# A change to a kernel

A Trainium2 kernel in Tile for eight cores. Each change is traced through the code before it is run; then its result is given, and at the end why.

## The inputs

From the reference program:

~~~python
kernel_name = 'mk_adaln_d2_jaxref_r8_4b4669'
~~~

The reference program's inputs, by name, type and shape, before any split over the cores:

~~~text
L0_attn_x: bfloat16 [16, 256, 128]
L0_attn_w_q: bfloat16 [128, 1024]
L0_attn_w_kv: bfloat16 [128, 1024]
L0_attn_w_o: bfloat16 [1024, 128]
L0_attn_k_weights: bfloat16 [1, 16, 1, 64]
L0_ffn_norm_weight: bfloat16 [128]
L0_ffn_router_w: bfloat16 [8, 128]
L0_ffn_router_b: bfloat16 [8]
L0_ffn_fc1_w: bfloat16 [8, 512, 128]
L0_ffn_fc1_b: bfloat16 [8, 512]
L0_ffn_fc2_w: bfloat16 [8, 128, 512]
L0_ffn_fc2_b: bfloat16 [8, 128]
L0_c: bfloat16 [16, 128]
L0_wmod: bfloat16 [128, 768]
L1_attn_Wq: bfloat16 [8, 16, 128, 64]
L1_attn_bq: bfloat16 [8, 16, 64]
L1_attn_Wk: bfloat16 [8, 16, 128, 64]
L1_attn_bk: bfloat16 [8, 16, 64]
L1_attn_Wv: bfloat16 [8, 16, 128, 64]
L1_attn_bv: bfloat16 [8, 16, 64]
L1_attn_Wo: bfloat16 [8, 1024, 128]
L1_attn_bo: bfloat16 [8, 128]
L1_attn_ln1_s: bfloat16 [8, 128]
L1_attn_ln1_b: bfloat16 [8, 128]
L1_attn_W1: bfloat16 [8, 128, 512]
L1_attn_b1: bfloat16 [8, 512]
L1_attn_W2: bfloat16 [8, 512, 128]
L1_attn_b2: bfloat16 [8, 128]
L1_attn_ln2_s: bfloat16 [8, 128]
L1_attn_ln2_b: bfloat16 [8, 128]
L1_ffn_Wg: bfloat16 [128, 8]
L1_ffn_We: bfloat16 [8, 128, 128]
L1_ffn_be: bfloat16 [8, 128]
L1_c: bfloat16 [16, 128]
L1_wmod: bfloat16 [128, 768]
~~~

## The kernel

This version passes the check below.

~~~python
from concourse import mybir
import concourse.bass as bass
from concourse.kernels.custom_comms.mesh import tile_mesh_allgather_device, tile_mesh_alltoall_device
dt = mybir.dt
AF = mybir.ActivationFunctionType
OP = mybir.AluOpType
AX = mybir.AxisListType
BF = dt.bfloat16
F32 = dt.float32
GROUPS = [list(range(8))]
ALLAX = ("core_a", "core_b", "hbm")
NL = 8
TW = 16777216.0
LNTW = 16.635532333438686
def input_shard_spec():
    return {
        "L0_attn_x": (ALLAX, None, None),
        "L0_c": (ALLAX, None),
        "L1_c": (ALLAX, None),
    }
def kernel(tc, ins, outs):
    nc = tc.nc
    V, S, G, T, D = nc.vector, nc.scalar, nc.gpsimd, nc.tensor, nc.sync
    from contextlib import ExitStack
    with ExitStack() as es:
        es.enter_context(nc.allow_low_precision(reason="bf16 kernel"))
        cp = es.enter_context(tc.sbuf_pool(name="const", bufs=1))
        wtp = es.enter_context(tc.sbuf_pool(name="wts", bufs=3))
        pp = es.enter_context(tc.psum_pool(name="psum", bufs=1))
        l0 = ExitStack()
        lp = l0.enter_context(tc.sbuf_pool(name="l0c", bufs=1))
        wp = l0.enter_context(tc.sbuf_pool(name="l0w", bufs=2))
        def big(name="big"):
            return pp.tile([128, 1024], F32, name=name, tag="big", bufs=3)
        def sm(shape, dtype=F32, name="sm"):
            return pp.tile(shape, dtype, name=name, tag="sm", bufs=2)
        ident = cp.tile([128, 128], BF, name="ident")
        G.memset(ident[:], 0.0)
        G.affine_select(out=ident[:], in_=ident[:], compare_op=OP.not_equal, fill=1.0, base=0,
                        pattern=[[-1, 128]], channel_multiplier=1)
        identf = cp.tile([128, 128], F32, name="identf")
        G.tensor_copy(out=identf[:], in_=ident[:])
        NEG = -1.0e9
        maskq4 = lp.tile([128, 4, 128], BF, name="maskq4")
        G.memset(maskq4[:], 0.0)
        G.affine_select(out=maskq4[:], in_=maskq4[:], compare_op=OP.is_ge, fill=NEG, base=0,
                        pattern=[[0, 4], [-1, 128]], channel_multiplier=1)
        maskT4 = lp.tile([128, 4, 128], BF, name="maskT4")
        G.memset(maskT4[:], 0.0)
        G.affine_select(out=maskT4[:], in_=maskT4[:], compare_op=OP.is_ge, fill=NEG, base=0,
                        pattern=[[0, 4], [1, 128]], channel_multiplier=-1)
        sel = lp.tile([128, 16, 128], BF, name="sel")
        G.memset(sel[:], 0.0)
        G.affine_select(out=sel[:], in_=sel[:], compare_op=OP.not_equal, fill=1.0, base=0,
                        pattern=[[-1, 16], [0, 128]], channel_multiplier=1)
        ones = cp.tile([128, 512], BF, name="ones")
        V.memset(ones[:], 1.0)
        mones = cp.tile([128, 128], BF, name="mones")
        V.memset(mones[:], -1.0)
        kbias = cp.tile([128, 1], F32, name="kbias")
        V.memset(kbias[:], LNTW - 1.0)
        nhalf = cp.tile([128, 8], F32, name="nhalf")
        V.memset(nhalf[:], -0.5)
        iota = lp.tile([128, 15], F32, name="iota")
        for j in range(15):
            V.memset(iota[:, j:j + 1], float(j + 1))
        x0 = lp.tile([128, 4, 128], BF, name="x0")
        D.dma_start(out=x0[:], in_=ins["L0_attn_x"][:, :, :].rearrange("b (t p) d -> p (b t) d", p=128))
        vr = lp.tile([128, 128], BF, name="vr")
        V.memset(vr[:], 0.0)
        D.dma_start(out=vr[64:66, :], in_=ins["L0_c"][:, :])
        D.dma_start(out=vr[66:68, :], in_=ins["L1_c"][:, :])
        D.dma_start(out=vr[68:76, :], in_=ins["L0_attn_k_weights"][:, :, :, :].rearrange("a h b v -> (a h b v)").rearrange("(j p) -> j p", p=128))
        D.dma_start(out=vr[0:64, :], in_=ins["L1_attn_bv"][:, :, :].rearrange("l h k -> (l h k)").rearrange("(j p) -> j p", p=128))
        D.dma_start(out=vr[76:84, :], in_=ins["L0_ffn_router_w"][:, :])
        D.dma_start(out=vr[84:116, :], in_=ins["L0_ffn_fc1_b"][:, :].rearrange("e (c p) -> (e c) p", p=128))
        D.dma_start(out=vr[116:117, :], in_=ins["L0_ffn_norm_weight"][:].unsqueeze(0))
        wmod = lp.tile([128, 2, 768], BF, name="wmod")
        for l in range(2):
            D.dma_start(out=wmod[:, l, :], in_=ins["L%d_wmod" % l][:, :])
        wq0 = lp.tile([128, 1024], BF, name="wq0")
        D.dma_start(out=wq0[:], in_=ins["L0_attn_w_q"][:, :])
        wkv0 = lp.tile([128, 1024], BF, name="wkv0")
        D.dma_start(out=wkv0[:], in_=ins["L0_attn_w_kv"][:, :])
        wo0 = lp.tile([128, 8, 128], BF, name="wo0")
        D.dma_start(out=wo0[:], in_=ins["L0_attn_w_o"][:, :].rearrange("(j p) d -> p j d", p=128))
        fc1n = wp.tile([128, 8, 4, 128], BF, name="fc1n", tag="PT0")
        D.dma_start(out=fc1n[:], in_=ins["L0_ffn_fc1_w"][:, :, :].rearrange("e (c p) h -> p e c h", p=128))
        fc2n = wp.tile([128, 8, 512], BF, name="fc2n", tag="PT0")
        D.dma_start(out=fc2n[:], in_=ins["L0_ffn_fc2_w"][:, :, :].rearrange("e h f -> h e f"))
        fb2 = lp.tile([1, 8, 128], BF, name="fb2")
        D.dma_start(out=fb2[:], in_=ins["L0_ffn_fc2_b"][:, :].unsqueeze(0))
        rb = lp.tile([1, 8], BF, name="rb")
        D.dma_start(out=rb[:], in_=ins["L0_ffn_router_b"][:].unsqueeze(0))
        pvr = sm([128, 128], BF, name="pvr")
        T.transpose(pvr[:], vr[:], ident[:])
        vec = cp.tile([128, 128], F32, name="vec")
        V.tensor_copy(out=vec[:], in_=pvr[:])
        rwT = vec[:, 76:84]
        nw = vec[:, 116:117]
        bv = vec[:, 0:64].rearrange("p (l j) -> p l j", j=8)
        fb1 = vec[:, 84:116].rearrange("p (e c) -> p e c", c=4)
        cT = vec[:, 64:68]
        Wq, Wk, Wv, Wo, W1, W2 = [], [], [], [], [], []
        rw = cp.tile([97, NL, 1024], BF, name="rw")
        G.memset(rw[0:2, :, :], TW)
        G.memset(rw[32:34, :, :], TW)
        D.dma_start(out=rw[0:1, :, :], in_=ins["L1_attn_bk"][:, :, :].rearrange("l h k -> l (h k)").unsqueeze(0))
        D.dma_start(out=rw[32:33, :, :], in_=ins["L1_attn_bq"][:, :, :].rearrange("l h k -> l (h k)").unsqueeze(0))
        V.tensor_scalar(out=rw[0:1, :, :], in0=rw[0:1, :, :], scalar1=TW, scalar2=None, op0=OP.mult)
        V.tensor_scalar(out=rw[32:33, :, :], in0=rw[32:33, :, :], scalar1=TW, scalar2=None, op0=OP.mult)
        D.dma_start(out=rw[64:65, :, 0:512], in_=ins["L1_attn_b1"][:, :].unsqueeze(0))
        D.dma_start(out=rw[96:97, :, 0:128], in_=ins["L1_attn_bo"][:, :].unsqueeze(0))
        D.dma_start(out=rw[96:97, :, 128:256], in_=ins["L1_attn_b2"][:, :].unsqueeze(0))
        lnv = {}
        for nm in ("ln1_s", "ln1_b", "ln2_s", "ln2_b"):
            t_ = cp.tile([128, NL, 128], BF, name=nm)
            D.dma_start(out=t_[:], in_=ins["L1_attn_" + nm][:, :].partition_broadcast(128))
            lnv[nm] = t_
        for l in range(NL):
            a = wtp.tile([128, 1024], BF, name="Wk")
            D.dma_start(out=a[:].rearrange("p (h k) -> p h k", h=16), in_=ins["L1_attn_Wk"][l].rearrange("h d k -> d h k"))
            Wk.append(a)
            a = wtp.tile([128, 1024], BF, name="Wq")
            D.dma_start(out=a[:].rearrange("p (h k) -> p h k", h=16), in_=ins["L1_attn_Wq"][l].rearrange("h d k -> d h k"))
            Wq.append(a)
            a = wtp.tile([128, 1024], BF, name="Wv")
            D.dma_start(out=a[:].rearrange("p (h k) -> p h k", h=16), in_=ins["L1_attn_Wv"][l].rearrange("h d k -> d h k"))
            Wv.append(a)
            a = wtp.tile([128, 8, 128], BF, name="Wo")
            D.dma_start(out=a[:], in_=ins["L1_attn_Wo"][l].rearrange("(j p) d -> p j d", p=128))
            Wo.append(a)
            a = wtp.tile([128, 512], BF, name="W1")
            D.dma_start(out=a[:], in_=ins["L1_attn_W1"][l])
            W1.append(a)
            a = wtp.tile([128, 4, 128], BF, name="W2")
            D.dma_start(out=a[:], in_=ins["L1_attn_W2"][l].rearrange("(j p) d -> p j d", p=128))
            W2.append(a)
        Wg = cp.tile([128, 8], BF, name="Wg")
        D.dma_start(out=Wg[:], in_=ins["L1_ffn_Wg"][:, :])
        We = cp.tile([128, 8, 128], BF, name="We")
        D.dma_start(out=We[:], in_=ins["L1_ffn_We"][:, :, :].rearrange("e d h -> d e h"))
        berow = cp.tile([1, 8, 128], BF, name="berow")
        D.dma_start(out=berow[:], in_=ins["L1_ffn_be"][:, :].unsqueeze(0))
        silu = lp.tile([128, 4], F32, name="silu")
        S.activation(silu[:], cT, AF.Silu)
        shi = lp.tile([128, 4], BF, name="shi")
        V.tensor_copy(out=shi[:], in_=silu[:])
        slo = lp.tile([128, 4], BF, name="slo")
        V.tensor_tensor(out=slo[:], in0=silu[:], in1=shi[:], op=OP.subtract)
        shib = lp.tile([128, 4, 128], BF, name="shib")
        V.tensor_copy(out=shib[:], in_=shi[:].unsqueeze(2).to_broadcast([128, 4, 128]))
        slob = lp.tile([128, 4, 128], BF, name="slob")
        V.tensor_copy(out=slob[:], in_=slo[:].unsqueeze(2).to_broadcast([128, 4, 128]))
        psm = sm([128, 2, 6, 2], name="psm")
        for l in range(2):
            for j in range(6):
                T.matmul(psm[:, l, j, :], wmod[:, l, j * 128:(j + 1) * 128], shi[:, 2 * l:2 * l + 2], start=True, stop=False)
                T.matmul(psm[:, l, j, :], wmod[:, l, j * 128:(j + 1) * 128], slo[:, 2 * l:2 * l + 2], start=False, stop=True)
        modT = cp.tile([128, 2, 6, 2], F32, name="modT")
        V.tensor_copy(out=modT[:], in_=psm[:])
        for j in (1, 4):
            V.tensor_scalar(out=modT[:, :, j, :], in0=modT[:, :, j, :], scalar1=1.0, scalar2=None, op0=OP.add)
        modB = []
        for l in range(2):
            mb = cp.tile([128, 2, 6, 128], F32, name="modB%d" % l)
            for b in range(2):
                pb = big("modps")
                for lo_, hi_ in ((0, 512), (512, 768)):
                    T.matmul(pb[:, lo_:hi_], shib[:, 2 * l + b, :], wmod[:, l, lo_:hi_], start=True, stop=False)
                    T.matmul(pb[:, lo_:hi_], slob[:, 2 * l + b, :], wmod[:, l, lo_:hi_], start=False, stop=True)
                V.tensor_copy(out=mb[:, b, :, :].rearrange("p j d -> p (j d)"), in_=pb[:, 0:768])
            for j in (1, 4):
                V.tensor_scalar(out=mb[:, :, j, :], in0=mb[:, :, j, :], scalar1=1.0, scalar2=None, op0=OP.add)
            for j in (2, 5):
                sg = lp.tile([128, 2, 128], F32, name="sg")
                mg = lp.tile([128, 2, 128], F32, name="mg")
                V.tensor_scalar(out=sg[:], in0=mb[:, :, j, :], scalar1=0.0, scalar2=2.0, op0=OP.is_ge, op1=OP.mult)
                V.tensor_scalar(out=sg[:], in0=sg[:], scalar1=-1.0, scalar2=None, op0=OP.add)
                V.tensor_tensor(out=mg[:], in0=mb[:, :, j, :], in1=sg[:], op=OP.mult)
                V.scalar_tensor_tensor(mb[:, :, j, :], mg[:], 0.25, sg[:], op0=OP.max, op1=OP.mult)
            modB.append(mb)
        fc1T = lp.tile([128, 8, 512], BF, name="fc1T")
        fc2T = lp.tile([128, 8, 4, 128], BF, name="fc2T")
        def fc_transposes(e):
            p1 = sm([128, 1024], BF, name="fct")
            for c in range(4):
                T.transpose(p1[:, c * 128:(c + 1) * 128], fc1n[:, e, c, :], ident[:])
                T.transpose(p1[:, 512 + c * 128:512 + (c + 1) * 128], fc2n[:, e, c * 128:(c + 1) * 128], ident[:])
            nc.any.tensor_copy(out=fc1T[:, e, :], in_=p1[:, 0:512])
            nc.any.tensor_copy(out=fc2T[:, e, :, :].rearrange("p c h -> p (c h)"), in_=p1[:, 512:1024])
        for e in range(8):
            fc_transposes(e)
        def ln_stats(src, n, eps, name):
            st = wp.tile([128, n, 6], F32, name=name + "st")
            mv = wp.tile([128, n, 2], F32, name=name + "mv")
            rs = wp.tile([128, n], F32, name=name + "rs")
            for i in range(n):
                V.bn_stats(out=st[:, i, :], in_=src[i])
                V.bn_aggr(out=mv[:, i, :], in_=st[:, i, :])
            G.tensor_scalar(out=rs[:], in0=mv[:, :, 1], scalar1=float(eps), scalar2=None, op0=OP.add)
            G.tensor_tensor(out=rs[:], in0=rs[:], in1=nhalf[:, 0:n], op=OP.pow)
            return mv, rs
        mv, rs = ln_stats([x0[:, i, :] for i in range(4)], 4, 1e-5, "l0a")
        xh = lp.tile([128, 4, 128], BF, name="xh")
        for i in range(4):
            V.tensor_scalar(out=xh[:, i, :], in0=x0[:, i, :], scalar1=mv[:, i, 0:1], scalar2=rs[:, i:i + 1], op0=OP.subtract, op1=OP.mult)
        pst = sm([128, 512], BF, name="pst")
        for i in range(4):
            T.transpose(pst[:, i * 128:(i + 1) * 128], xh[:, i, :], ident[:])
        hT = lp.tile([128, 512], BF, name="hT")
        for b in range(2):
            V.tensor_scalar(out=hT[:, b * 256:(b + 1) * 256], in0=pst[:, b * 256:(b + 1) * 256],
                            scalar1=modT[:, 0, 1, b:b + 1], scalar2=modT[:, 0, 0, b:b + 1], op0=OP.mult, op1=OP.add)
        qT = lp.tile([128, 8, 512], BF, name="qT", tag="qT")
        kT = lp.tile([128, 8, 512], BF, name="kT")
        kvt = lp.tile([128, 4, 1024], BF, name="kvt")
        kws = cp.tile([128, 8], F32, name="kws")
        V.tensor_scalar(out=kws[:], in0=vec[:, 68:76], scalar1=1.0, scalar2=None, op0=OP.add)
        for jj in range(4):
            pq = big("pq")
            for u in range(2):
                j = jj * 2 + u
                T.matmul(pq[:, u * 512:(u + 1) * 512], wq0[:, j * 128:(j + 1) * 128], hT[:], start=True, stop=True)
            S.activation(qT[:, 2 * jj:2 * jj + 2, :].rearrange("p a n -> p (a n)"), pq[:], AF.Copy)
            pk = big("pk")
            for u in range(2):
                j = jj * 2 + u
                T.matmul(pk[:, u * 512:(u + 1) * 512], wkv0[:, j * 128:(j + 1) * 128], hT[:], start=True, stop=True)
                V.tensor_scalar(out=kT[:, j, :], in0=pk[:, u * 512:(u + 1) * 512], scalar1=kws[:, j:j + 1], scalar2=None, op0=OP.mult)
        for i in range(4):
            pv = big("pv")
            for u in range(2):
                T.matmul(pv[:, u * 512:(u + 1) * 512], hT[:, i * 128:(i + 1) * 128], wkv0[:, u * 512:(u + 1) * 512], start=True, stop=True)
            S.activation(kvt[:, i, :], pv[:], AF.Copy)
        negm = lp.tile([128, 4, 16], BF, name="negm")
        negmT = lp.tile([128, 4, 128], BF, name="negmT")
        G.memset(negmT[:], 0.0)
        x1 = lp.tile([128, 4, 128], F32, name="x1")
        SC = 1.0 / (128.0 ** 0.5)
        BLK = [(0, 0, True), (1, 1, True), (1, 0, False)]
        for b in range(2):
            o = b * 256
            nm2 = wp.tile([128, 3, 16], F32, name="nm2")
            for bl, (qt, kt, msk) in enumerate(BLK):
                for hg in range(2):
                    p1 = big("lg").rearrange("p (a u k) -> p a u k", a=2, u=4)
                    if msk:
                        for a in range(2):
                            T.matmul(p1[:, a, :, :], ident[:], maskq4[:], start=True, stop=False)
                    for u in range(4):
                        for a in range(2):
                            r = slice(a * 64, a * 64 + 64)
                            T.matmul(p1[:, a, u, :], qT[r, hg * 4 + u, o + qt * 128:o + qt * 128 + 128],
                                     kT[r, hg * 4 + u, o + kt * 128:o + kt * 128 + 128], start=not msk, stop=(not msk) or u == 3)
                    V.tensor_reduce(out=nm2[:, bl, hg * 8:(hg + 1) * 8], in_=p1.rearrange("p a u k -> p (a u) k"), axis=AX.X, op=OP.max, negate=True)
            V.tensor_copy(out=negm[:, 2 * b, :], in_=nm2[:, 0, :])
            V.tensor_tensor(out=negm[:, 2 * b + 1, :], in0=nm2[:, 1, :], in1=nm2[:, 2, :], op=OP.min)
            pmt = sm([16, 2, 128], BF, name="pmt")
            for t in range(2):
                T.transpose(pmt[:, t, :], negm[:, 2 * b + t, :], ident[:])
            V.tensor_copy(out=negmT[0:16, 2 * b:2 * b + 2, :], in_=pmt[:])
            PT = wp.tile([128, 3, 16, 128], BF, name="PT", tag="PT0")
            for bl, (qt, kt, msk) in enumerate(BLK):
                for hg in range(2):
                    p2 = big("lt").rearrange("p (a u k) -> p a u k", a=2, u=4)
                    for a in range(2):
                        if msk:
                            T.matmul(p2[:, a, :, :], ident[:], maskT4[:], start=True, stop=False)
                        for u in range(4):
                            T.matmul(p2[:, a, u, :], sel[:, hg * 8 + a * 4 + u, :], negmT[:, 2 * b + qt, :], start=(not msk) and u == 0, stop=False)
                    for u in range(4):
                        for a in range(2):
                            r = slice(a * 64, a * 64 + 64)
                            T.matmul(p2[:, a, u, :], kT[r, hg * 4 + u, o + kt * 128:o + kt * 128 + 128],
                                     qT[r, hg * 4 + u, o + qt * 128:o + qt * 128 + 128], start=False, stop=u == 3)
                    S.activation(PT[:, bl, hg * 8:(hg + 1) * 8, :].rearrange("p h q -> p (h q)"), p2.rearrange("p a u k -> p (a u k)"), AF.Exp, scale=SC)
            for t in range(2):
                py = big("py")
                pz = sm([128, 16], name="pz")
                for h in range(16):
                    ch = (h // 8) * 8 + (h % 2) * 4 + (h % 8) // 2
                    srcs = [(PT[:, 0, ch, :], 2 * b)] if t == 0 else [(PT[:, 2, ch, :], 2 * b), (PT[:, 1, ch, :], 2 * b + 1)]
                    for n_, (l_, ti) in enumerate(srcs):
                        st, sp = n_ == 0, n_ == len(srcs) - 1
                        T.matmul(py[:, h * 64:(h + 1) * 64], l_, kvt[:, ti, h * 64:(h + 1) * 64], start=st, stop=sp)
                        T.matmul(pz[:, h:h + 1], l_, ones[:, 0:1], start=st, stop=sp)
                ri = wp.tile([128, 16], F32, name="ri")
                V.reciprocal(out=ri[:], in_=pz[:])
                yt = wp.tile([128, 16, 64], BF, name="yt")
                V.tensor_tensor(out=yt[:], in0=py[:].rearrange("p (h v) -> p h v", v=64), in1=ri[:].unsqueeze(2).to_broadcast([128, 16, 64]), op=OP.mult)
                pyT = sm([128, 1024], BF, name="pyT")
                for j in range(8):
                    T.transpose(pyT[:, j * 128:(j + 1) * 128], yt[:, 2 * j:2 * j + 2, :].rearrange("p h v -> p (h v)"), ident[:])
                yT = wp.tile([128, 8, 128], BF, name="yT")
                S.activation(yT[:].rearrange("p j n -> p (j n)"), pyT[:], AF.Copy)
                po = sm([128, 128], name="po")
                for j in range(8):
                    T.matmul(po[:], yT[:, j, :], wo0[:, j, :], start=j == 0, stop=j == 7)
                i = 2 * b + t
                V.tensor_tensor(out=x1[:, i, :], in0=po[:], in1=modB[0][:, b, 2, :], op=OP.mult)
                V.tensor_tensor(out=x1[:, i, :], in0=x1[:, i, :], in1=x0[:, i, :], op=OP.add)
        mv, rs = ln_stats([x1[:, i, :] for i in range(4)], 4, 1e-5, "l0f")
        hf = lp.tile([128, 4, 128], F32, name="hf")
        ssq = wp.tile([128, 4], F32, name="ssq")
        hsq = lp.tile([128, 4, 128], F32, name="hsq")
        for i in range(4):
            V.tensor_scalar(out=hf[:, i, :], in0=x1[:, i, :], scalar1=mv[:, i, 0:1], scalar2=rs[:, i:i + 1], op0=OP.subtract, op1=OP.mult)
            V.tensor_tensor(out=hf[:, i, :], in0=hf[:, i, :], in1=modB[0][:, i // 2, 4, :], op=OP.mult)
            V.tensor_tensor(out=hf[:, i, :], in0=hf[:, i, :], in1=modB[0][:, i // 2, 3, :], op=OP.add)
            V.scalar_tensor_tensor(hsq[:, i, :], hf[:, i, :], 1.0, hf[:, i, :], op0=OP.mult, op1=OP.mult, accum_out=ssq[:, i:i + 1])
        rr = wp.tile([128, 4], F32, name="rr")
        G.tensor_scalar(out=rr[:], in0=ssq[:], scalar1=1.0 / 128.0, scalar2=1e-5, op0=OP.mult, op1=OP.add)
        G.tensor_tensor(out=rr[:], in0=rr[:], in1=nhalf[:, 0:4], op=OP.pow)
        xn = lp.tile([128, 4, 128], F32, name="xn")
        for i in range(4):
            V.tensor_scalar(out=xn[:, i, :], in0=hf[:, i, :], scalar1=rr[:, i:i + 1], scalar2=None, op0=OP.mult)
        pst = sm([128, 512], name="pst")
        for i in range(4):
            T.transpose(pst[:, i * 128:(i + 1) * 128], xn[:, i, :], identf[:])
        xnTf = lp.tile([128, 512], F32, name="xnTf")
        V.tensor_scalar(out=xnTf[:], in0=pst[:], scalar1=nw, scalar2=None, op0=OP.mult)
        xnT = lp.tile([128, 512], BF, name="xnT")
        G.tensor_copy(out=xnT[:], in_=xnTf[:])
        plg = sm([128, 4, 8], name="plg")
        for i in range(4):
            T.matmul(plg[:, i, :], xnTf[:, i * 128:(i + 1) * 128], rwT, start=True, stop=False)
            T.matmul(plg[:, i, :], ones[0:1, 0:128], rb[0:1, :], start=False, stop=True)
        mx = wp.tile([128, 4], F32, name="mx")
        V.tensor_reduce(out=mx[:], in_=plg[:], axis=AX.X, op=OP.max)
        pr = wp.tile([128, 4, 8], F32, name="pr")
        V.tensor_tensor(out=pr[:], in0=plg[:], in1=mx[:].unsqueeze(2).to_broadcast([128, 4, 8]), op=OP.subtract)
        S.activation(pr[:], pr[:], AF.Exp)
        sme = wp.tile([128, 4], F32, name="sme")
        V.tensor_reduce(out=sme[:], in_=pr[:], axis=AX.X, op=OP.add)
        V.reciprocal(out=sme[:], in_=sme[:])
        prm = lp.tile([128, 8, 4], F32, name="prm")
        V.tensor_tensor(out=prm[:].rearrange("p e t -> p t e"), in0=pr[:], in1=sme[:].unsqueeze(2).to_broadcast([128, 4, 8]), op=OP.mult)
        vals = lp.tile([128, 8, 4], F32, name="vals")
        tile_mesh_alltoall_device(tc, vals[:], prm[:], replica_groups=GROUPS)
        lo = cp.tile([128, 1], F32, name="lo")
        V.memset(lo[:], 0.0)
        onesf = lp.tile([128, 128], BF, name="onesf")
        V.memset(onesf[:], 1.0)
        w = 1.0
        for rd in range(6):
            w = w / 16.0
            th = wp.tile([128, 15], F32, name="th")
            V.tensor_scalar(out=th[:], in0=iota[:], scalar1=w, scalar2=lo[:, 0:1], op0=OP.mult, op1=OP.add)
            cm = lp.tile([128, 15, 32], BF, name="cm")
            V.tensor_tensor(out=cm[:], in0=vals[:].rearrange("p r t -> p (r t)").unsqueeze(1).to_broadcast([128, 15, 32]),
                            in1=th[:].unsqueeze(2).to_broadcast([128, 15, 32]), op=OP.is_ge)
            cn = wp.tile([128, 15], BF, name="cn")
            V.tensor_reduce(out=cn[:], in_=cm[:], axis=AX.X, op=OP.add)
            pc = sm([128, 15], name="pc")
            T.matmul(pc[:], onesf[:], cn[:], start=True, stop=True)
            ge = wp.tile([128, 15], F32, name="ge")
            mm_ = wp.tile([128, 1], F32, name="mm_")
            V.tensor_scalar(out=ge[:], in0=pc[:], scalar1=512.0, scalar2=0.0, op0=OP.is_ge, op1=OP.add, accum_out=mm_[:, 0:1])
            V.scalar_tensor_tensor(lo[:], mm_[:], w, lo[:], op0=OP.mult, op1=OP.add)
        thr = cp.tile([128, 8, 1], F32, name="thr")
        tile_mesh_allgather_device(tc, thr[:], lo[:], "R p f -> S p R f", replica_groups=GROUPS)
        gt = wp.tile([128, 4, 8], F32, name="gt")
        V.tensor_tensor(out=gt[:], in0=prm[:].rearrange("p e t -> p t e"), in1=thr[:, :, 0].unsqueeze(1).to_broadcast([128, 4, 8]), op=OP.is_ge)
        V.tensor_tensor(out=gt[:], in0=gt[:], in1=prm[:].rearrange("p e t -> p t e"), op=OP.mult)
        gs = wp.tile([128, 4], F32, name="gs")
        V.tensor_reduce(out=gs[:], in_=gt[:], axis=AX.X, op=OP.add)
        V.tensor_scalar(out=gs[:], in0=gs[:], scalar1=1e-9, scalar2=None, op0=OP.max)
        V.reciprocal(out=gs[:], in_=gs[:])
        V.tensor_tensor(out=gt[:], in0=gt[:], in1=gs[:].unsqueeze(2).to_broadcast([128, 4, 8]), op=OP.mult)
        ye = lp.tile([128, 8, 512], BF, name="ye", tag="qT")
        for e in range(8):
            hm = wp.tile([128, 4, 512], BF, name="hm", tag="PT1")
            for cc in range(2):
                ph = big("ph")
                for u in range(2):
                    c = cc * 2 + u
                    T.matmul(ph[:, u * 512:(u + 1) * 512], fc1T[:, e, c * 128:(c + 1) * 128], xnT[:], start=True, stop=True)
                    S.activation(hm[:, c, :], ph[:, u * 512:(u + 1) * 512], AF.Gelu, bias=fb1[:, e, c:c + 1])
            pe_ = sm([128, 4, 128], name="pe_")
            for i in range(4):
                for c in range(4):
                    T.matmul(pe_[:, i, :], hm[:, c, i * 128:(i + 1) * 128], fc2T[:, e, c, :], start=c == 0, stop=False)
                T.matmul(pe_[:, i, :], ones[0:1, 0:128], fb2[0:1, e, :], start=False, stop=True)
            V.tensor_copy(out=ye[:, e, :], in_=pe_[:].rearrange("p i h -> p (i h)"))
        acc = lp.tile([128, 4, 128], F32, name="acc")
        for e in range(8):
            for i in range(4):
                if e == 0:
                    V.tensor_scalar(out=acc[:, i, :], in0=ye[:, e, i * 128:(i + 1) * 128], scalar1=gt[:, i, e:e + 1], scalar2=None, op0=OP.mult)
                else:
                    V.scalar_tensor_tensor(acc[:, i, :], ye[:, e, i * 128:(i + 1) * 128], gt[:, i, e:e + 1], acc[:, i, :], op0=OP.mult, op1=OP.add)
        x2 = cp.tile([128, 4, 128], F32, name="x2")
        for b in range(2):
            for t in range(2):
                i = 2 * b + t
                V.tensor_tensor(out=acc[:, i, :], in0=acc[:, i, :], in1=modB[0][:, b, 5, :], op=OP.mult)
                V.tensor_tensor(out=x2[:, i, :], in0=acc[:, i, :], in1=x1[:, i, :], op=OP.add)
        l0.close()
        wp = es.enter_context(tc.sbuf_pool(name="l1w", bufs=2))
        w1 = es.enter_context(tc.sbuf_pool(name="l1s", bufs=1))
        mv, rs = ln_stats([x2[:, i, :] for i in range(4)], 4, 1e-5, "l1a")
        xb, xT = [], []
        for b in range(2):
            hb = wp.tile([128, 2, 128], F32, name="hb")
            xb_ = wp.tile([128, 2, 128], BF, name="xb%d" % b)
            for t in range(2):
                i = 2 * b + t
                V.tensor_scalar(out=hb[:, t, :], in0=x2[:, i, :], scalar1=mv[:, i, 0:1], scalar2=rs[:, i:i + 1], op0=OP.subtract, op1=OP.mult)
                V.tensor_tensor(out=hb[:, t, :], in0=hb[:, t, :], in1=modB[1][:, b, 1, :], op=OP.mult)
                V.tensor_tensor(out=xb_[:, t, :], in0=hb[:, t, :], in1=modB[1][:, b, 0, :], op=OP.add)
            xb.append(xb_)
        def transpose_x(src, b, nm, scale):
            p_ = sm([128, 256], BF, name="ptx")
            for t in range(2):
                T.transpose(p_[:, t * 128:(t + 1) * 128], src[:, t, :], ident[:])
            o_ = wp.tile([128, 256], BF, name=nm + str(b))
            V.tensor_scalar(out=o_[:], in0=p_[:], scalar1=scale, scalar2=None, op0=OP.mult)
            return o_
        for b in range(2):
            xT.append(transpose_x(xb[b], b, "xT", TW))
        st = [dict(), dict()]
        def fmap_k(ps, out):
            E_ = wp.tile([128, 1024], BF, name="E_")
            S.activation(E_[:], ps[:], AF.Exp, bias=kbias[:], scale=1.0 / TW)
            V.scalar_tensor_tensor(out, E_[:], TW, ps[:], op0=OP.min, op1=OP.max)
        def fmap_q(ps, out):
            u_ = wp.tile([128, 1024], F32, name="u_")
            V.tensor_scalar(out=u_[:], in0=ps[:], scalar1=TW, scalar2=None, op0=OP.min)
            n_ = wp.tile([128, 1024], dt.int32, name="n_")
            S.activation(n_[:], u_[:], AF.Exp, bias=kbias[:], scale=1.0 / TW)
            V.tensor_tensor(out=out, in0=n_[:], in1=ps[:], op=OP.max)
        def k_tile(l, b, t):
            pk = big("pk")
            for u in range(2):
                T.matmul(pk[:, u * 512:(u + 1) * 512], xT[b][:, t * 128:(t + 1) * 128], Wk[l][:, u * 512:(u + 1) * 512], start=True, stop=False)
                T.matmul(pk[:, u * 512:(u + 1) * 512], ones[0:2, 0:128], rw[0:2, l, u * 512:(u + 1) * 512], start=False, stop=True)
            K_ = wp.tile([128, 1024], BF, name="K%d%d" % (b, t))
            fmap_k(pk, K_[:])
            st[b][("K", t)] = K_
        def q_group(l, b, g):
            if g == 0:
                st[b]["Q"] = wp.tile([128, 8, 256], BF, name="Q%d" % b)
            pq = big("pq")
            for u in range(4):
                c = g * 4 + u
                T.matmul(pq[:, u * 256:(u + 1) * 256], Wq[l][:, c * 128:(c + 1) * 128], xT[b][:], start=True, stop=False)
                T.matmul(pq[:, u * 256:(u + 1) * 256], rw[32:34, l, c * 128:(c + 1) * 128], ones[32:34, 0:256], start=False, stop=True)
            fmap_q(pq, st[b]["Q"][:, g * 4:(g + 1) * 4, :].rearrange("p c n -> p (c n)"))
        def kv_sums(l, b):
            Kf = [st[b][("K", 0)], st[b][("K", 1)]]
            pss = sm([128, 16], name="pss")
            for c in range(8):
                for t in range(2):
                    T.matmul(pss[:, c:c + 1], Kf[t][:, c * 128:(c + 1) * 128], ones[:, 0:1], start=t == 0, stop=t == 1)
            pg = big("pg")
            for u in range(2):
                for t in range(2):
                    T.matmul(pg[:, u * 512:(u + 1) * 512], xb[b][:, t, :], Kf[t][:, u * 512:(u + 1) * 512], start=t == 0, stop=t == 1)
            ws = wp.tile([128, 8], F32, name="ws%d" % b)
            V.tensor_scalar(out=ws[:], in0=pss[:, 0:8], scalar1=1.0e6 / TW / TW, scalar2=None, op0=OP.mult)
            kk = wp.tile([128, 8], F32, name="kk%d" % b)
            V.tensor_scalar(out=kk[:], in0=pss[:, 0:8], scalar1=1e-20, scalar2=None, op0=OP.max)
            rk = wp.tile([128, 8], F32, name="rk%d" % b)
            V.reciprocal(out=rk[:], in_=kk[:])
            Pm = wp.tile([128, 1024], BF, name="Pm")
            V.tensor_tensor(out=Pm[:], in0=pg[:], in1=Wv[l][:], op=OP.mult)
            for c in range(8):
                T.matmul(pss[:, 8 + c:9 + c], Pm[:, c * 128:(c + 1) * 128], ones[:, 0:1], start=True, stop=True)
            c2 = wp.tile([128, 8], F32, name="c2%d" % b)
            V.tensor_tensor(out=c2[:], in0=rk[:], in1=pss[:, 8:16], op=OP.mult)
            V.scalar_tensor_tensor(c2[:], c2[:], -1.0, bv[:, l, :], op0=OP.mult, op1=OP.subtract)
            wos = wp.tile([128, 8, 128], BF, name="wos%d" % b)
            G.tensor_tensor(out=wos[:], in0=Wo[l][:], in1=c2[:].unsqueeze(2).to_broadcast([128, 8, 128]), op=OP.mult)
            st[b]["ws"], st[b]["wos"] = ws, wos
        def gate(l, b):
            Q, ws = st[b]["Q"], st[b]["ws"]
            e_ = wp.tile([128, 8, 256], BF, name="e%d" % b)
            for c in range(8):
                S.activation(Q[:, c, :], Q[:, c, :], AF.Ln, bias=1.0, scale=ws[:, c:c + 1])
            for g in range(2):
                S.activation(e_[:, g * 4:(g + 1) * 4, :].rearrange("p c n -> p (c n)"), Q[:, g * 4:(g + 1) * 4, :].rearrange("p c n -> p (c n)"), AF.Exp, scale=-1.0)
            st[b]["e"] = e_
        def y_const(l, b):
            wos = st[b]["wos"]
            py = sm([128, 2, 128], name="py")
            st[b]["py"] = py
            e_ = st[b]["e"]
            for t in range(2):
                T.matmul(py[:, t, :], ones[96:97, 0:128], rw[96:97, l, 0:128], start=True, stop=False)
                for c in range(8):
                    T.matmul(py[:, t, :], mones[:], wos[:, c, :], start=False, stop=False)
                for c in range(8):
                    T.matmul(py[:, t, :], e_[:, c, t * 128:(t + 1) * 128], wos[:, c, :], start=False, stop=c == 7)
        def ln_apply(r, b, s_, b_, nm):
            mv, rs = ln_stats([r[:, t, :] for t in range(2)], 2, 1e-6, "ln%d" % b)
            u_ = wp.tile([128, 2, 128], F32, name="lu%d" % b)
            o_ = wp.tile([128, 2, 128], BF, name=nm)
            for t in range(2):
                V.scalar_tensor_tensor(u_[:, t, :], r[:, t, :], mv[:, t, 0:1], s_, op0=OP.subtract, op1=OP.mult)
            for t in range(2):
                V.scalar_tensor_tensor(o_[:, t, :], u_[:, t, :], rs[:, t:t + 1], b_, op0=OP.mult, op1=OP.add)
            return o_
        def g1(l, b):
            g_ = wp.tile([128, 2, 128], BF, name="g%d" % b)
            S.activation(g_[:], st[b]["py"][:], AF.Gelu_apprx_tanh)
            st[b]["g"] = g_
        def ln1(l, b):
            r_ = wp.tile([128, 2, 128], F32, name="r%d" % b)
            V.tensor_tensor(out=r_[:], in0=st[b]["g"][:], in1=xb[b][:], op=OP.add)
            xm = ln_apply(r_, b, lnv["ln1_s"][:, l, :], lnv["ln1_b"][:, l, :], "xm%d" % b)
            st[b]["xm"] = xm
            xmT = transpose_x(xm, b, "xmT", 1.0)
            ph = big("ph")
            for c in range(4):
                T.matmul(ph[:, c * 256:(c + 1) * 256], W1[l][:, c * 128:(c + 1) * 128], xmT[:], start=True, stop=False)
                T.matmul(ph[:, c * 256:(c + 1) * 256], rw[64:65, l, c * 128:(c + 1) * 128], ones[64:65, 0:256], start=False, stop=True)
            st[b]["ph"] = ph
        def mlp(l, b):
            h1 = wp.tile([128, 4, 256], BF, name="h1%d" % b)
            ph = st[b]["ph"]
            S.activation(h1[:].rearrange("p c n -> p (c n)"), ph[:], AF.Gelu_apprx_tanh)
            p2 = sm([128, 2, 128], name="p2")
            for t in range(2):
                T.matmul(p2[:, t, :], ones[96:97, 0:128], rw[96:97, l, 128:256], start=True, stop=False)
                for c in range(4):
                    T.matmul(p2[:, t, :], h1[:, c, t * 128:(t + 1) * 128], W2[l][:, c, :], start=False, stop=c == 3)
            st[b]["p2"] = p2
        def g2(l, b):
            g_ = wp.tile([128, 2, 128], BF, name="g%d" % b)
            S.activation(g_[:], st[b]["p2"][:], AF.Gelu_apprx_tanh)
            st[b]["g"] = g_
        def ln2(l, b):
            r2 = wp.tile([128, 2, 128], F32, name="r%d" % b)
            V.tensor_tensor(out=r2[:], in0=st[b]["g"][:], in1=st[b]["xm"][:], op=OP.add)
            xb[b] = ln_apply(r2, b, lnv["ln2_s"][:, l, :], lnv["ln2_b"][:, l, :], "xb%d" % b)
            if l < NL - 1:
                xT[b] = transpose_x(xb[b], b, "xT", TW)
        for l in range(NL):
            S.preload_act_table_set("natural_log_exp_and_others")
            k_tile(l, 0, 0)
            k_tile(l, 0, 1)
            q_group(l, 0, 0)
            kv_sums(l, 0)
            q_group(l, 0, 1)
            k_tile(l, 1, 0)
            k_tile(l, 1, 1)
            gate(l, 0)
            q_group(l, 1, 0)
            kv_sums(l, 1)
            q_group(l, 1, 1)
            y_const(l, 0)
            gate(l, 1)
            y_const(l, 1)
            for b in range(2):
                g1(l, b)
            for b in range(2):
                ln1(l, b)
            for b in range(2):
                mlp(l, b)
            for b in range(2):
                g2(l, b)
            for b in range(2):
                ln2(l, b)
        x3 = w1.tile([128, 4, 128], F32, name="x3")
        for b in range(2):
            for t in range(2):
                i = 2 * b + t
                V.tensor_tensor(out=x3[:, i, :], in0=xb[b][:, t, :], in1=modB[1][:, b, 2, :], op=OP.mult)
                V.tensor_tensor(out=x3[:, i, :], in0=x3[:, i, :], in1=x2[:, i, :], op=OP.add)
        mv, rs = ln_stats([x3[:, i, :] for i in range(4)], 4, 1e-5, "l1f")
        xh = wp.tile([128, 4, 128], F32, name="xh")
        for i in range(4):
            V.tensor_scalar(out=xh[:, i, :], in0=x3[:, i, :], scalar1=mv[:, i, 0:1], scalar2=rs[:, i:i + 1], op0=OP.subtract, op1=OP.mult)
        pst = sm([128, 512], name="pst")
        for i in range(4):
            T.transpose(pst[:, i * 128:(i + 1) * 128], xh[:, i, :], identf[:])
        h3f = w1.tile([128, 512], F32, name="h3f")
        for b in range(2):
            V.tensor_scalar(out=h3f[:, b * 256:(b + 1) * 256], in0=pst[:, b * 256:(b + 1) * 256],
                            scalar1=modT[:, 1, 4, b:b + 1], scalar2=modT[:, 1, 3, b:b + 1], op0=OP.mult, op1=OP.add)
        h3 = w1.tile([128, 512], BF, name="h3")
        G.tensor_copy(out=h3[:], in_=h3f[:])
        wgf = w1.tile([128, 8], F32, name="wgf")
        G.tensor_copy(out=wgf[:], in_=Wg[:])
        pl = sm([128, 4, 8], name="pl")
        for i in range(4):
            T.matmul(pl[:, i, :], h3f[:, i * 128:(i + 1) * 128], wgf[:], start=True, stop=True)
        lg = wp.tile([128, 4, 8], F32, name="lg")
        V.tensor_copy(out=lg[:], in_=pl[:])
        m8 = wp.tile([128, 4, 8], F32, name="m8")
        for i in range(4):
            V.max(out=m8[:, i, :], in_=lg[:, i, :])
        ek = wp.tile([128, 4, 8], F32, name="ek")
        V.tensor_tensor(out=ek[:], in0=lg[:], in1=m8[:, :, 0:1].to_broadcast([128, 4, 8]), op=OP.subtract)
        S.activation(ek[:], ek[:], AF.Exp)
        mk = wp.tile([128, 4, 8], F32, name="mk")
        V.tensor_tensor(out=mk[:], in0=lg[:], in1=m8[:, :, 1:2].to_broadcast([128, 4, 8]), op=OP.is_ge)
        V.tensor_tensor(out=ek[:], in0=ek[:], in1=mk[:], op=OP.mult)
        sg_ = wp.tile([128, 4], F32, name="sg_")
        V.tensor_reduce(out=sg_[:], in_=ek[:], axis=AX.X, op=OP.add)
        V.reciprocal(out=sg_[:], in_=sg_[:])
        V.tensor_tensor(out=ek[:], in0=ek[:], in1=sg_[:].unsqueeze(2).to_broadcast([128, 4, 8]), op=OP.mult)
        ob = w1.tile([128, 4, 128], BF, name="ob")
        ac = wp.tile([128, 4, 128], F32, name="ac")
        for i in range(4):
            pe_ = big("pe2")
            for u in range(2):
                T.matmul(pe_[:, u * 512:(u + 1) * 512], h3[:, i * 128:(i + 1) * 128], We[:, u * 4:(u + 1) * 4, :].rearrange("p e h -> p (e h)"), start=True, stop=False)
                T.matmul(pe_[:, u * 512:(u + 1) * 512], ones[0:1, 0:128], berow[0:1, u * 4:(u + 1) * 4, :].rearrange("p e h -> p (e h)"), start=False, stop=True)
            for e in range(8):
                if e == 0:
                    V.tensor_scalar(out=ac[:, i, :], in0=pe_[:, 0:128], scalar1=ek[:, i, 0:1], scalar2=None, op0=OP.mult)
                else:
                    V.scalar_tensor_tensor(ac[:, i, :], pe_[:, e * 128:(e + 1) * 128], ek[:, i, e:e + 1], ac[:, i, :], op0=OP.mult, op1=OP.add)
            V.tensor_tensor(out=ac[:, i, :], in0=ac[:, i, :], in1=modB[1][:, i // 2, 5, :], op=OP.mult)
            V.tensor_tensor(out=ob[:, i, :], in0=ac[:, i, :], in1=x3[:, i, :], op=OP.add)
        every = w1.tile([128, 8, 512], BF, name="every")
        tile_mesh_allgather_device(tc, every[:], ob[:].rearrange("p i d -> p (i d)"), "R p f -> S p R f", replica_groups=GROUPS)
        for r in range(8):
            eng = D if r % 2 == 0 else S
            eng.dma_start(out=outs[0][2 * r:2 * r + 2, :, :].rearrange("b (t p) d -> p (b t) d", p=128),
                          in_=every[:, r, :].rearrange("p (i d) -> p i d", i=4))
~~~

## The check

Each version is built for the chip and then run in the instruction-level simulator with its race detector on. The run must end, and the outputs must be finite and agree with the reference within bounds. A version can fail by a data race, a semaphore race, a deadlock, NaN or inf, wrong values, a read of memory that it has not written, or a refusal by the build. The simulator fills memory that was never written with NaN and refuses most reads of bytes that still belong to an earlier tile. Tile gives a tile its slot at its first write; tiles of one tag take their slots in the order in which the code first writes them, while other ready work may be reordered; a deadlock over slots is found when the kernel is built.

## Change 1, to the kernel above

~~~diff
--- before.py
+++ after.py
@@ -198,8 +198,7 @@
             for i in range(n):
                 V.bn_stats(out=st[:, i, :], in_=src[i])
                 V.bn_aggr(out=mv[:, i, :], in_=st[:, i, :])
-            G.tensor_scalar(out=rs[:], in0=mv[:, :, 1], scalar1=float(eps), scalar2=None, op0=OP.add)
-            G.tensor_tensor(out=rs[:], in0=rs[:], in1=nhalf[:, 0:n], op=OP.pow)
+            G.tensor_scalar(out=rs[:], in0=mv[:, :, 1], scalar1=float(eps), scalar2=-0.5, op0=OP.add, op1=OP.pow)
             return mv, rs
         mv, rs = ln_stats([x0[:, i, :] for i in range(4)], 4, 1e-5, "l0a")
         xh = lp.tile([128, 4, 128], BF, name="xh")
@@ -415,30 +414,26 @@
             for t in range(2):
                 T.transpose(p_[:, t * 128:(t + 1) * 128], src[:, t, :], ident[:])
             o_ = wp.tile([128, 256], BF, name=nm + str(b))
-            V.tensor_scalar(out=o_[:], in0=p_[:], scalar1=scale, scalar2=None, op0=OP.mult)
+            S.activation(o_[:], p_[:], AF.Copy, scale=scale)
             return o_
         for b in range(2):
             xT.append(transpose_x(xb[b], b, "xT", TW))
         st = [dict(), dict()]
-        def fmap_k(ps, out):
-            E_ = wp.tile([128, 1024], BF, name="E_")
-            S.activation(E_[:], ps[:], AF.Exp, bias=kbias[:], scale=1.0 / TW)
-            V.scalar_tensor_tensor(out, E_[:], TW, ps[:], op0=OP.min, op1=OP.max)
-        def fmap_q(ps, out):
-            u_ = wp.tile([128, 1024], F32, name="u_")
-            V.tensor_scalar(out=u_[:], in0=ps[:], scalar1=TW, scalar2=None, op0=OP.min)
-            n_ = wp.tile([128, 1024], dt.int32, name="n_")
-            S.activation(n_[:], u_[:], AF.Exp, bias=kbias[:], scale=1.0 / TW)
-            V.tensor_tensor(out=out, in0=n_[:], in1=ps[:], op=OP.max)
-        def k_tile(l, b, t):
+        def kmm(l, b, t):
             pk = big("pk")
             for u in range(2):
                 T.matmul(pk[:, u * 512:(u + 1) * 512], xT[b][:, t * 128:(t + 1) * 128], Wk[l][:, u * 512:(u + 1) * 512], start=True, stop=False)
                 T.matmul(pk[:, u * 512:(u + 1) * 512], ones[0:2, 0:128], rw[0:2, l, u * 512:(u + 1) * 512], start=False, stop=True)
+            st[b][("pk", t)] = pk
+        def kexp(l, b, t):
+            E_ = wp.tile([128, 1024], BF, name="E_")
+            S.activation(E_[:], st[b][("pk", t)][:], AF.Exp, bias=kbias[:], scale=1.0 / TW)
+            st[b][("E", t)] = E_
+        def kmax(l, b, t):
             K_ = wp.tile([128, 1024], BF, name="K%d%d" % (b, t))
-            fmap_k(pk, K_[:])
+            V.scalar_tensor_tensor(K_[:], st[b][("E", t)][:], TW, st[b][("pk", t)][:], op0=OP.min, op1=OP.max)
             st[b][("K", t)] = K_
-        def q_group(l, b, g):
+        def qmm(l, b, g):
             if g == 0:
                 st[b]["Q"] = wp.tile([128, 8, 256], BF, name="Q%d" % b)
             pq = big("pq")
@@ -446,8 +441,18 @@
                 c = g * 4 + u
                 T.matmul(pq[:, u * 256:(u + 1) * 256], Wq[l][:, c * 128:(c + 1) * 128], xT[b][:], start=True, stop=False)
                 T.matmul(pq[:, u * 256:(u + 1) * 256], rw[32:34, l, c * 128:(c + 1) * 128], ones[32:34, 0:256], start=False, stop=True)
-            fmap_q(pq, st[b]["Q"][:, g * 4:(g + 1) * 4, :].rearrange("p c n -> p (c n)"))
-        def kv_sums(l, b):
+            st[b][("pq", g)] = pq
+        def qmin(l, b, g):
+            u_ = wp.tile([128, 1024], F32, name="u_")
+            V.tensor_scalar(out=u_[:], in0=st[b][("pq", g)][:], scalar1=TW, scalar2=None, op0=OP.min)
+            st[b][("u", g)] = u_
+        def qexp(l, b, g):
+            n_ = wp.tile([128, 1024], dt.int32, name="n_")
+            S.activation(n_[:], st[b][("u", g)][:], AF.Exp, bias=kbias[:], scale=1.0 / TW)
+            st[b][("n", g)] = n_
+        def qmax(l, b, g):
+            V.tensor_tensor(out=st[b]["Q"][:, g * 4:(g + 1) * 4, :].rearrange("p c n -> p (c n)"), in0=st[b][("n", g)][:], in1=st[b][("pq", g)][:], op=OP.max)
+        def sums(l, b):
             Kf = [st[b][("K", 0)], st[b][("K", 1)]]
             pss = sm([128, 16], name="pss")
             for c in range(8):
@@ -457,31 +462,37 @@
             for u in range(2):
                 for t in range(2):
                     T.matmul(pg[:, u * 512:(u + 1) * 512], xb[b][:, t, :], Kf[t][:, u * 512:(u + 1) * 512], start=t == 0, stop=t == 1)
+            st[b]["pss"], st[b]["pg"] = pss, pg
+        def small1(l, b):
+            pss = st[b]["pss"]
             ws = wp.tile([128, 8], F32, name="ws%d" % b)
             V.tensor_scalar(out=ws[:], in0=pss[:, 0:8], scalar1=1.0e6 / TW / TW, scalar2=None, op0=OP.mult)
             kk = wp.tile([128, 8], F32, name="kk%d" % b)
             V.tensor_scalar(out=kk[:], in0=pss[:, 0:8], scalar1=1e-20, scalar2=None, op0=OP.max)
             rk = wp.tile([128, 8], F32, name="rk%d" % b)
             V.reciprocal(out=rk[:], in_=kk[:])
+            st[b]["ws"], st[b]["rk"] = ws, rk
+        def pm(l, b):
             Pm = wp.tile([128, 1024], BF, name="Pm")
-            V.tensor_tensor(out=Pm[:], in0=pg[:], in1=Wv[l][:], op=OP.mult)
+            V.tensor_tensor(out=Pm[:], in0=st[b]["pg"][:], in1=Wv[l][:], op=OP.mult)
             for c in range(8):
-                T.matmul(pss[:, 8 + c:9 + c], Pm[:, c * 128:(c + 1) * 128], ones[:, 0:1], start=True, stop=True)
+                T.matmul(st[b]["pss"][:, 8 + c:9 + c], Pm[:, c * 128:(c + 1) * 128], ones[:, 0:1], start=True, stop=True)
+        def coef(l, b):
             c2 = wp.tile([128, 8], F32, name="c2%d" % b)
-            V.tensor_tensor(out=c2[:], in0=rk[:], in1=pss[:, 8:16], op=OP.mult)
+            V.tensor_tensor(out=c2[:], in0=st[b]["rk"][:], in1=st[b]["pss"][:, 8:16], op=OP.mult)
             V.scalar_tensor_tensor(c2[:], c2[:], -1.0, bv[:, l, :], op0=OP.mult, op1=OP.subtract)
             wos = wp.tile([128, 8, 128], BF, name="wos%d" % b)
             G.tensor_tensor(out=wos[:], in0=Wo[l][:], in1=c2[:].unsqueeze(2).to_broadcast([128, 8, 128]), op=OP.mult)
-            st[b]["ws"], st[b]["wos"] = ws, wos
-        def gate(l, b):
+            st[b]["wos"] = wos
+        def gln(l, b, g):
             Q, ws = st[b]["Q"], st[b]["ws"]
-            e_ = wp.tile([128, 8, 256], BF, name="e%d" % b)
-            for c in range(8):
+            for c in range(g * 4, g * 4 + 4):
                 S.activation(Q[:, c, :], Q[:, c, :], AF.Ln, bias=1.0, scale=ws[:, c:c + 1])
-            for g in range(2):
-                S.activation(e_[:, g * 4:(g + 1) * 4, :].rearrange("p c n -> p (c n)"), Q[:, g * 4:(g + 1) * 4, :].rearrange("p c n -> p (c n)"), AF.Exp, scale=-1.0)
-            st[b]["e"] = e_
-        def y_const(l, b):
+        def gexp(l, b, g):
+            if g == 0:
+                st[b]["e"] = wp.tile([128, 8, 256], BF, name="e%d" % b)
+            S.activation(st[b]["e"][:, g * 4:(g + 1) * 4, :].rearrange("p c n -> p (c n)"), st[b]["Q"][:, g * 4:(g + 1) * 4, :].rearrange("p c n -> p (c n)"), AF.Exp, scale=-1.0)
+        def ymm(l, b):
             wos = st[b]["wos"]
             py = sm([128, 2, 128], name="py")
             st[b]["py"] = py
@@ -492,8 +503,18 @@
                     T.matmul(py[:, t, :], mones[:], wos[:, c, :], start=False, stop=False)
                 for c in range(8):
                     T.matmul(py[:, t, :], e_[:, c, t * 128:(t + 1) * 128], wos[:, c, :], start=False, stop=c == 7)
-        def ln_apply(r, b, s_, b_, nm):
-            mv, rs = ln_stats([r[:, t, :] for t in range(2)], 2, 1e-6, "ln%d" % b)
+        def gelu_small(l, b, src):
+            g_ = wp.tile([128, 2, 128], BF, name="g%d" % b)
+            S.activation(g_[:], st[b][src][:], AF.Gelu_apprx_tanh)
+            st[b]["g"] = g_
+        def lnst(l, b, res):
+            r_ = wp.tile([128, 2, 128], F32, name="r%d" % b)
+            V.tensor_tensor(out=r_[:], in0=st[b]["g"][:], in1=res[:], op=OP.add)
+            st[b]["r"] = r_
+            st[b]["mv"], st[b]["rs"] = ln_stats([r_[:, t, :] for t in range(2)], 2, 1e-6, "ln%d" % b)
+        def lnap(l, b, nm, which):
+            r, mv, rs = st[b]["r"], st[b]["mv"], st[b]["rs"]
+            s_, b_ = lnv["ln%d_s" % which][:, l, :], lnv["ln%d_b" % which][:, l, :]
             u_ = wp.tile([128, 2, 128], F32, name="lu%d" % b)
             o_ = wp.tile([128, 2, 128], BF, name=nm)
             for t in range(2):
@@ -501,67 +522,96 @@
             for t in range(2):
                 V.scalar_tensor_tensor(o_[:, t, :], u_[:, t, :], rs[:, t:t + 1], b_, op0=OP.mult, op1=OP.add)
             return o_
-        def g1(l, b):
-            g_ = wp.tile([128, 2, 128], BF, name="g%d" % b)
-            S.activation(g_[:], st[b]["py"][:], AF.Gelu_apprx_tanh)
-            st[b]["g"] = g_
-        def ln1(l, b):
-            r_ = wp.tile([128, 2, 128], F32, name="r%d" % b)
-            V.tensor_tensor(out=r_[:], in0=st[b]["g"][:], in1=xb[b][:], op=OP.add)
-            xm = ln_apply(r_, b, lnv["ln1_s"][:, l, :], lnv["ln1_b"][:, l, :], "xm%d" % b)
-            st[b]["xm"] = xm
-            xmT = transpose_x(xm, b, "xmT", 1.0)
+        def w1mm(l, b, xmT):
             ph = big("ph")
             for c in range(4):
                 T.matmul(ph[:, c * 256:(c + 1) * 256], W1[l][:, c * 128:(c + 1) * 128], xmT[:], start=True, stop=False)
                 T.matmul(ph[:, c * 256:(c + 1) * 256], rw[64:65, l, c * 128:(c + 1) * 128], ones[64:65, 0:256], start=False, stop=True)
             st[b]["ph"] = ph
-        def mlp(l, b):
+        def gelu_h(l, b):
             h1 = wp.tile([128, 4, 256], BF, name="h1%d" % b)
-            ph = st[b]["ph"]
-            S.activation(h1[:].rearrange("p c n -> p (c n)"), ph[:], AF.Gelu_apprx_tanh)
+            S.activation(h1[:].rearrange("p c n -> p (c n)"), st[b]["ph"][:], AF.Gelu_apprx_tanh)
+            st[b]["h1"] = h1
+        def w2mm(l, b):
+            h1 = st[b]["h1"]
             p2 = sm([128, 2, 128], name="p2")
             for t in range(2):
                 T.matmul(p2[:, t, :], ones[96:97, 0:128], rw[96:97, l, 128:256], start=True, stop=False)
                 for c in range(4):
                     T.matmul(p2[:, t, :], h1[:, c, t * 128:(t + 1) * 128], W2[l][:, c, :], start=False, stop=c == 3)
             st[b]["p2"] = p2
-        def g2(l, b):
-            g_ = wp.tile([128, 2, 128], BF, name="g%d" % b)
-            S.activation(g_[:], st[b]["p2"][:], AF.Gelu_apprx_tanh)
-            st[b]["g"] = g_
-        def ln2(l, b):
-            r2 = wp.tile([128, 2, 128], F32, name="r%d" % b)
-            V.tensor_tensor(out=r2[:], in0=st[b]["g"][:], in1=st[b]["xm"][:], op=OP.add)
-            xb[b] = ln_apply(r2, b, lnv["ln2_s"][:, l, :], lnv["ln2_b"][:, l, :], "xb%d" % b)
-            if l < NL - 1:
-                xT[b] = transpose_x(xb[b], b, "xT", TW)
+        ET = mybir.EngineType
+        ms = tc.manual_schedule(engines={ET.PE, ET.Activation, ET.DVE})
+        ms.__enter__()
         for l in range(NL):
             S.preload_act_table_set("natural_log_exp_and_others")
-            k_tile(l, 0, 0)
-            k_tile(l, 0, 1)
-            q_group(l, 0, 0)
-            kv_sums(l, 0)
-            q_group(l, 0, 1)
-            k_tile(l, 1, 0)
-            k_tile(l, 1, 1)
-            gate(l, 0)
-            q_group(l, 1, 0)
-            kv_sums(l, 1)
-            q_group(l, 1, 1)
-            y_const(l, 0)
-            gate(l, 1)
-            y_const(l, 1)
+            kmm(l, 0, 0)
+            qmm(l, 0, 0)
+            kmm(l, 0, 1)
+            qmin(l, 0, 0)
+            kexp(l, 0, 0)
+            kmax(l, 0, 0)
+            qmm(l, 0, 1)
+            kexp(l, 0, 1)
+            qmin(l, 0, 1)
+            kmax(l, 0, 1)
+            qexp(l, 0, 0)
+            qmax(l, 0, 0)
+            sums(l, 0)
+            kmm(l, 1, 0)
+            qexp(l, 0, 1)
+            small1(l, 0)
+            qmax(l, 0, 1)
+            pm(l, 0)
+            kexp(l, 1, 0)
+            qmm(l, 1, 0)
+            coef(l, 0)
+            kmm(l, 1, 1)
+            kexp(l, 1, 1)
+            qmin(l, 1, 0)
+            gln(l, 0, 0)
+            kmax(l, 1, 0)
+            qmm(l, 1, 1)
+            kmax(l, 1, 1)
+            qmin(l, 1, 1)
+            gln(l, 0, 1)
+            qexp(l, 1, 0)
+            sums(l, 1)
+            qmax(l, 1, 0)
+            qexp(l, 1, 1)
+            small1(l, 1)
+            qmax(l, 1, 1)
+            pm(l, 1)
+            coef(l, 1)
+            gexp(l, 0, 0)
+            gexp(l, 0, 1)
+            gln(l, 1, 0)
+            gexp(l, 1, 0)
+            gln(l, 1, 1)
+            gexp(l, 1, 1)
+            ymm(l, 0)
+            ymm(l, 1)
+            S.preload_act_table_set("gelu_apprx_tanh_and_others")
+            xms = [None, None]
             for b in range(2):
-                g1(l, b)
+                gelu_small(l, b, "py")
+                lnst(l, b, xb[b])
+            xmT = [None, None]
             for b in range(2):
-                ln1(l, b)
+                xms[b] = lnap(l, b, "xm%d" % b, 1)
+                xmT[b] = transpose_x(xms[b], b, "xmT", 1.0)
             for b in range(2):
-                mlp(l, b)
+                w1mm(l, b, xmT[b])
+                gelu_h(l, b)
             for b in range(2):
-                g2(l, b)
+                w2mm(l, b)
+                gelu_small(l, b, "p2")
+                lnst(l, b, xms[b])
             for b in range(2):
-                ln2(l, b)
+                xb[b] = lnap(l, b, "xb%d" % b, 2)
+                if l < NL - 1:
+                    xT[b] = transpose_x(xb[b], b, "xT", TW)
+        ms.__exit__(None, None, None)
         x3 = w1.tile([128, 4, 128], F32, name="x3")
         for b in range(2):
             for t in range(2):
~~~

### Trace

1. The diff, in order.
 - `ln_stats`: the two Pool instructions (add eps, then `tensor_tensor` pow against `nhalf`) become one `G.tensor_scalar` with `scalar2=-0.5, op1=OP.pow`; it touches `mv[:, :, 1]` and `rs`.
 - `transpose_x`: the evacuation of `p_` (tag `sm`, bf16) moves from V to `S.activation(..., AF.Copy, scale=scale)`.
 - `fmap_k`, `fmap_q`, `k_tile`, `q_group` are split into `kmm/kexp/kmax` and `qmm/qmin/qexp/qmax`; `big` tiles now live across calls.
 - `kv_sums` becomes `sums/small1/pm/coef`; `pss` (tag `sm`) and `pg` (tag `big`) are carried in `st`.
 - `gate` becomes `gln/gexp` per half; `y_const` becomes `ymm`.
 - The layernorm and MLP helpers become `gelu_small/lnst/lnap/w1mm/gelu_h/w2mm`.
 - The layer loop is reordered inside `tc.manual_schedule(engines={PE, Activation, DVE})`, with a second table preload per layer.

2. Is the fused Pool instruction right in value and legal? The old pair computed `(var+eps)` to the power `nhalf` = -0.5; the new one computes the same in one pass with an immediate. For n=4, input `mv[:, :, 1]` is [128,4] with step 2, output [128,4], both SBUF, so Pool's ban on PSUM does not apply. Pool already executes `pow` in `tensor_tensor`, and still does for `rr`, and already takes two-op `tensor_scalar` there (`scalar1=1.0/128.0, scalar2=1e-5`). Whether the scalar form accepts pow on Pool is something the Trainium skill does not say. The printed lines show both halves in use separately, not this combination. This remains a small build risk. No in-place write is involved any more.

3. Is the ACT evacuation legal? `p_` is a bf16 PSUM tile and `o_` is bf16 SBUF. The Trainium skill's page on PSUM lets ScalarE read any dtype at an element-aligned address, and narrow restrictions concern writes to PSUM, while this write goes to SBUF. `scale` is 16777216.0 or 1.0, an immediate. A power of two leaves the bf16 mantissa alone, so the result equals the V version. The ACT page lists copy as a filler in every set, so the preceding `gelu_apprx_tanh_and_others` does not harm it.

4. Does the manual order run `big` (3 slots) into a cycle? For layer 0: `kmm(0,0)`, `qmm(0,0)`, `kmm(0,1)` take slots 0, 1, 2. `qmm(0,1)` needs a fourth; before it the code has `kexp(0,0)` and `kmax(0,0)`, the last readers of the first pk, so slot 0 comes free. Live: pq00, pk01, pq01. `kmax(0,1)` frees pk01 and `qmax(0,0)` frees pq00 before `sums(l, 0)` writes pg and `kmm(l, 1, 0)` writes pk10. Live: pq01, pg0, pk10, three. `qmax(0,1)` and `pm(0)` free two before `qmm(1,0)` and `kmm(1,1)`. Live: pk10, pq10, pk11. `kmax(1,0)` precedes `qmm(1,1)`; `kmax(1,1)` precedes `sums(1)`. Live: pq10, pq11, pg1. `qmax(1,0)`, `qmax(1,1)` and `pm(1)` empty them before `w1mm`, whose two `ph` tiles are released by `gelu_h`. Layer 7 repeats this and layer 1 starts with all three free. Each request follows the releasing reader in written order, so every wait points backward.

5. Do the `sm` slots (2) close? `pss` for b=0 spans `sums(0)` to `coef(0)`; `sums(1)` comes after `coef(0)`. `coef(1)` precedes both `ymm` calls, whose two `py` tiles fill both slots. Each is read by `gelu_small(l, b, "py")` before the `ptx` transposes. Each `ptx` is read by the Copy directly after. `p2` for b=0 is read by `gelu_small` before `w2mm(l, 1)`. At most two are live.

6. The SBUF tags with two buffers: `E_` is written in the order 00, 01, 10, 11; `kexp(1,0)` follows `kmax(0,0)` and `kmax(0,1)`. `u_` is written by `qmin(0,0)`, `qmin(0,1)`, then `qmin(1,0)`, after both `qexp(0,*)`. `n_` is drained by each `qmax` before a third is written. `g`, `r`, `lu` and the `ln` stats tags are written twice per layer per b and last read within that pass, before the third write. `xm0` and `xb0` overlap at most with their own predecessor. The sizes and tags match the old ones, so the pool's total does not grow.

7. Does any step read a name before it is written? `gln(l,0,0)` needs `Q[:,0:4]` from `qmax(0,0)` and `ws` from `small1(0)`, both earlier; `gln(0,1)` follows `qmax(0,1)`. `gln(1,0)` follows `qmax(1,0)` and `small1(1)`. `gexp(g=0)` makes the `e` tile and `gexp(g=1)` reuses it; `ymm` keeps `e_ = st[b]["e"]`. `coef` reads `rk`, stored by `small1`, and `pss[:, 8:16]`, written in `pm`. `lnst` for the first norm takes `xb[b]`, still this layer's; the second takes `xms[b]`, assigned just above. `st[b]["mv"]` is replaced only after `lnap` consumed it.

8. PSUM flags: `pm` issues start=True into columns 8..15 of the bank whose columns 0..7 hold sums. The page on PSUM says `first_mm` clears bits and not data, and each of these groups is complete before the next, so `small1`'s values survive. In `ymm` group t=0 stops before t=1 starts in the same bank; `qmm` likewise closes each 256-column group. Tile serialises bank sharing between engines.

9. Do the unscheduled engines close a loop with the fixed order? `wos` on Pool needs `c2`, from `coef`, ahead of `ymm`; `rs` on Pool needs `mv` from V, ahead of `lnap`. Weight DMAs for layer 3 wait for layer 0's last readers, and layer 0 needs none of them. No backward edge reaches forward.

10. The table preloads: the natural-log set holds Exp and Ln, used for all of `kexp/qexp/gln/gexp`; the gelu preload comes after the last `gexp`. Fixed order on ACT keeps each function in its set. The set's name follows the listed pattern.

11. Forecast: the slots, names and PSUM groups close. The riskiest new access is the fourth `big` tile in `qmm(l, 0, 1)`, closed by `kmax(l, 0, 0)` on the line before it. What remains open is a refusal of pow in Pool's scalar form, or of a builder name, with nothing printed against either. A pass is likeliest.

Verdict before the run: it passes the check (chance of passing: 75 in 100).

### Result

The version was refused by the build.

~~~text
AssertionError: tensor_scalar on nc.gpsimd: op0=add and op1=pow must each be one of bypass, add, subtract, mult, max, min, is_equal, is_gt, is_ge, is_le, is_lt, the Pool engine's TENSOR_SCALAR op set (neuron-cc: NCC_IXCG966 "Instruction engine check failed (Pool)"; a bit-vector op pair is a Vector-engine-only form there, NCC_IBIR766). not_equal and the bit-vector ops run on nc.vector.tensor_scalar; divide, pow, mod and abs_max on neither engine's tensor_scalar
~~~

## Trying a fix

Steps 2 and 11 of the trace already left this refusal open. The message's op0=add and op1=pow are the fused `G.tensor_scalar` in `ln_stats`: add is in the listed Pool set and pow is not, and pow is in neither engine's tensor_scalar, so moving it to V would not help. The old `tensor_tensor` pow against `nhalf` has to return.

~~~diff
--- before.py
+++ after.py
@@ -199,5 +199,6 @@
                 V.bn_stats(out=st[:, i, :], in_=src[i])
                 V.bn_aggr(out=mv[:, i, :], in_=st[:, i, :])
-            G.tensor_scalar(out=rs[:], in0=mv[:, :, 1], scalar1=float(eps), scalar2=-0.5, op0=OP.add, op1=OP.pow)
+            G.tensor_scalar(out=rs[:], in0=mv[:, :, 1], scalar1=float(eps), scalar2=None, op0=OP.add)
+            G.tensor_tensor(out=rs[:], in0=rs[:], in1=nhalf[:, 0:n], op=OP.pow)
             return mv, rs
         mv, rs = ln_stats([x0[:, i, :] for i in range(4)], 4, 1e-5, "l0a")
~~~

The restored pair is what the passing kernel ran, with add alone in `tensor_scalar` and pow in `tensor_tensor`, and n is 4 or 2 against the 8 columns of `nhalf`. No other printed `tensor_scalar` uses pow. The refusal came early in the build, so it may have hidden a fault in the manual order or a builder name; the three `big` and two `sm` slots count out backward, so a pass is likely. Chance of passing: 80 in 100.

The patched version passed the check.

The run confirms that taking `pow` out of `tensor_scalar` cures the refusal, and that the reordered loop builds and passes; the patched version was not run on a chip. It gives up only the fusion in `ln_stats`, so a second Pool instruction returns. "has to return" is too strong: the message bars `pow` from `tensor_scalar` and prescribes no replacement. No other printed line needs the same repair.

## Why change 1 failed

The deciding rule is the builder's, given by the message: an op is admitted for each instruction on each engine, so `pow` in Pool's `tensor_tensor` is no evidence for `pow` in its `tensor_scalar`. Before the change the scalar form carried only the add, and the `nhalf` tile supplied the exponent as a tensor operand, which kept these lines inside the rule.

On a chip. The build refuses this version, so no program exists and nothing reaches a chip.

The trace in hindsight. Step 2 reached the exact line and named the open question, but weighed it as "a small build risk". It leaned on two separate facts, that Pool runs `pow` in `tensor_tensor` and runs two-op `tensor_scalar` elsewhere, as if legality of an op carried over between instructions. Step 11 then discounted the risk with "nothing printed against either".

The printed code held a hint. The passing kernel keeps a constant tile, `V.memset(nhalf[:], -0.5)`, only to feed `pow` as a tensor operand. It does so both in `ln_stats` and for `rr`, where a two-op `G.tensor_scalar` with mult and add stands right beside it. A tile for a constant that an immediate could supply suggests that the immediate form was unavailable. That is evidence and no proof; the rule itself is in the message.

The slot counts of steps 4 to 6 agree with the printed order, and the patched version, which keeps that loop, passed the check.

To carry over. When a change fuses two instructions into a `tensor_scalar`, check each op against that instruction's own op set on that engine: `pow` is accepted in Pool's `tensor_tensor` and refused in its `tensor_scalar`. A constant tile kept only to feed one op, such as `nhalf`, is a reason to doubt the immediate form.
